# A change to a kernel

A Trainium2 kernel in raw Bass for eight cores. Each change is traced through the code before it is run; then its result is given, and at the end why.

## The inputs

The reference program's inputs, by name, type and shape, before any split over the cores:

~~~text
L0_attn_x: float32 [4, 4096, 1024]
L0_attn_wq: float32 [1024, 1024]
L0_attn_wk: float32 [256, 1024]
L0_attn_wv: float32 [256, 1024]
L0_attn_wo: float32 [1024, 1024]
L0_attn_q_norm_w: float32 [64]
L0_attn_k_norm_w: float32 [64]
L0_ffn_W_r: float32 [1024, 1024]
L0_ffn_W_k: float32 [1024, 1024]
L0_ffn_W_v: float32 [1024, 1024]
L0_ffn_mu_r: float32 [1024]
L0_ffn_mu_k: float32 [1024]
~~~

## The kernel

This version passes the check below. Parts that the changes do not touch are left out, as marked.

~~~python
import numpy as np
import concourse.bass as bass
import concourse.mybir as mybir
from concourse.bass_utils import run_bass_kernel_spmd
F32 = mybir.dt.float32
AF = mybir.ActivationFunctionType
ALU = mybir.AluOpType
D = 1024
NCH = 8
NH = 16
HD = 64
B, L = 4, 4096
CORE_T = 2048
HALO = 16
TILE = 512
NT = CORE_T // TILE
TT = TILE + HALO
BLOCKS = [(0, 112), (112, 112), (224, 112), (336, 112), (448, 64)]
NB = len(BLOCKS)
NSTEP = 2 * NB
NU = 11
NLOAD = 22
NEG = -1e30
SHIFT = 8.0
# ... lines 25 to 47 left out
KQ, QM, QL, F0, F1, R0, R1, O0, O1, W0, W1 = range(NU)
XN, XK, XR, AT, KA = range(5)
PROD = [XN, XN, XN, XK, XK, XR, XR, AT, AT, KA, KA]
LOADS = [[0, 1], [2, 3], [4], [6, 7], [8, 9], [10, 11], [12, 13], [14, 15], [16, 17], [18, 19], [20, 21]]
VLOAD = 5
def build_program():
    nc = bass.Bass("TRN2", target_bir_lowering=False, dynamic_dma_scratch_size=1024)
    xin = nc.dram_tensor("xin", [D, CORE_T + HALO], F32, kind="ExternalInput").ap()
    yout = nc.dram_tensor("yout", [D, CORE_T], F32, kind="ExternalOutput").ap()
    w_all = nc.dram_tensor("w_all", [NLOAD * 128, 2048], F32, kind="ExternalInput").ap()
    c_mask = nc.dram_tensor("c_mask", [128, 1792], F32, kind="ExternalInput").ap()
    c_blk = nc.dram_tensor("c_blk", [128, 128], F32, kind="ExternalInput").ap()
    c_selq = nc.dram_tensor("c_selq", [128, 64], F32, kind="ExternalInput").ap()
    c_selqt = nc.dram_tensor("c_selqt", [128, 256], F32, kind="ExternalInput").ap()
    c_vec = nc.dram_tensor("c_vec", [128, 32], F32, kind="ExternalInput").ap()
    sb = lambda name, shape: nc.alloc_sbuf_tensor(name, shape, F32).ap()
    pm = lambda name, shape: nc.alloc_psum_tensor(name, shape, F32).ap()
    xn = sb("xn", [128, NCH * TT])
    xry = sb("xry", [128, NCH * TILE])
    xkr = sb("xkr", [128, NCH * TILE])
    kact = sb("kact", [128, NCH * TILE])
    qbuf = sb("qbuf", [128, NCH * TILE])
    tbufs = [sb("tbuf0", [128, 4096]), sb("tbuf1", [128, 4096])]
    wslots = [sb("wslot0", [128, 3584]), sb("wslot1", [128, 3584]),
# ... lines 72 to 76 left out
    pbuf = sb("pbuf", [128, 2 * 1024])
    rden = sb("rden", [128, 448])
    ksq = sb("ksq", [128, 2 * TILE])
    khs = sb("khs", [128, 2 * HALO])
    bhd = sb("bhd", [128, 4 * HALO])
    qstd = sb("qstd", [128, TILE])
    sumx = sb("sumx", [128, TT])
    sumsq = sb("sumsq", [128, TT])
# ... lines 85 to 94 left out
    psN = pm("psN", [128, 512])
    psO = pm("psO", [128, 512])
    psD = [pm("psD0", [128, 512]), pm("psD1", [128, 512]), pm("psD2", [128, 512]), pm("psD3", [128, 512])]
    SCALE, EPS_LN, EPS_RMS, ZERO, FIRST = (vec[:, i:i + 1] for i in range(5))
    QNW, KNW = vec[:, 5:6], vec[:, 6:7]
    MUR = [vec[:, 8 + i:9 + i] for i in range(NCH)]
    MUK = [vec[:, 16 + i:17 + i] for i in range(NCH)]
    v3 = lambda ap, n: ap.rearrange("p (c t) -> p c t", t=n)
    ch = lambda buf, ci: buf[:, TILE * ci: TILE * ci + TILE]
    xnc = lambda ci, lo, n: xn[:, TT * ci + lo: TT * ci + lo + n]
    xn3, xry3, xkr3, kact3, qbuf3 = v3(xn, TT), v3(xry, TILE), v3(xkr, TILE), v3(kact, TILE), v3(qbuf, TILE)
    kbuf3, ct3, mask4 = v3(kbuf, TT), v3(pbuf, TILE), v3(mask, 448)
    RAW = {XN: xn3[:, :, HALO:TT], XK: xkr3, XR: xry3, AT: qbuf3, KA: kact3}
    def tparts(tt, prod):
        t4 = tbufs[(5 * tt + prod) % 2].rearrange("p (k c t) -> p k c t", k=4, c=4)
        t3 = t4[:, 2] if prod == XN else RAW[prod][:, 0:4, 256:512]
        return t4[:, 0], t4[:, 1], t3, t4[:, 3]
    sqparts = [kact, tbufs[1]]
    def quarter(j, row, col):
        tok = slice(256 * col, 256 * col + 256)
        if j == KQ:
            ktok = slice(HALO + 256 * col, HALO + 256 * col + 256)
            return [(0, 256, kbuf3[:, row:row + 1, ktok]), (256, 512, qbuf3[:, 4 * row:4 * row + 1, tok])]
        if j == QM:
            return [(0, 512, qbuf3[:, 4 * row + 1:4 * row + 3, tok])]
        if j == QL:
            return [(0, 256, qbuf3[:, 4 * row + 3:4 * row + 4, tok])]
        if j in (F0, F1):
            return [(0, 512, kact3[:, 4 * row + 2 * (j - F0):4 * row + 2 * (j - F0) + 2, tok])]
        if j in (R0, R1):
            return [(0, 512, xkr3[:, 4 * row + 2 * (j - R0):4 * row + 2 * (j - R0) + 2, tok])]
        return [(0, 512, ct3[:, 2 * row:2 * row + 2, tok])]
    width = lambda j: 256 * len(LOADS[j])
    sem = lambda name: nc.semaphore(name).__enter__()
    s_const, s_vec, s_init, s_x = sem("const"), sem("vec"), sem("init"), sem("x")
    s_x0 = [[sem("x0h%dc%d" % (h, i)) for i in range(NCH)] for h in range(2)]
    s_wa, s_sumx = sem("wa"), sem("sumx")
    s_w = [sem("w0"), sem("w1"), sem("w2"), sem("w3")]
    s_s12, s_s34 = sem("s12"), sem("s34")
    s_free = [sem("free%d" % i) for i in range(4)]
    s_p1, s_p6, s_p2, s_p7, s_p4, s_p3 = (sem(n) for n in ("p1", "p6", "p2", "p7", "p4", "p3"))
    s_p1c, s_p5, s_p5c = sem("p1c"), sem("p5"), sem("p5c")
    s_u2, s_c22, s_c11, s_c21 = sem("u2"), sem("c22"), sem("c11"), sem("c21")
    s_t = sem("tparts")
    s_xsq, s_sums, s_stat = sem("xsq"), sem("sums"), sem("stat")
    s_msq, s_var, s_std, s_xn = sem("msq"), sem("var"), sem("std"), sem("xn")
    s_lnsq, s_lnadd = sem("lnsq"), sem("lnadd")
    s_ksq, s_kss, s_kstd, s_kn = sem("ksq"), sem("kss"), sem("kstd"), sem("kn")
    s_bhd, s_kh, s_khsq, s_khss, s_khstd = sem("bhd"), sem("kh"), sem("khsq"), sem("khss"), sem("khstd")
    s_qsq, s_qss, s_qstd, s_qrec = sem("qsq"), sem("qss"), sem("qstd"), sem("qrec")
    s_bc, s_bco, s_qn = sem("bc"), sem("bco"), sem("qn")
    s_vmm, s_v, s_halo, s_xk, s_xr = sem("vmm"), sem("v"), sem("halo"), sem("xk"), sem("xr")
    s_ncopy, s_den = sem("ncopy"), sem("den")
    s_s, s_mask, s_exp, s_pv, s_att = sem("s"), sem("mask"), sem("exp"), sem("pv"), sem("att")
    s_kact, s_r = sem("kact"), sem("r")
    s_xres, s_post, s_y = sem("xres"), sem("post"), sem("y")
    PARTS = [(0, HALO + 256), (HALO + 256, 256)]
    PART_PS = [(psS[:, 0:HALO + 256], psS[:, 512:768 + HALO]), (psN[:, 0:256], psO[:, 0:256])]
    order = []
    for tt in range(NT):
        for j in range(NU):
            order += [("G1", tt, j), ("G2", tt, j), ("G3", tt, j)]
            if j == QL:
                order += [("V", tt, g) for g in range(5)] + [("BC", tt, c) for c in (0, 2, 4, 6)]
    BANK = {job: (i % 4, i // 4) for i, job in enumerate(order)}
    def sync_program(e):
        def load_w(tt, pos):
            n = NLOAD * tt + pos
            dst = wslots[n % 4][:, 0:2048]
            e.dma_start(out=dst, in_=w_all[128 * pos:128 * pos + 128, :]).then_inc(s_w[n % 4], 16)
        xin3 = xin.rearrange("(c p) t -> p c t", p=128)
        yout3 = yout.rearrange("(c p) t -> p c t", p=128)
        for h, (lo, n) in enumerate(PARTS):
            for ci in range(NCH):
                e.dma_start(out=xnc(ci, lo, n), in_=xin3[:, ci, lo:lo + n]).then_inc(s_x0[h][ci], 16)
                if h == 0 and ci == 0:
                    e.dma_start(out=vec[:, :], in_=c_vec[:, :]).then_inc(s_vec, 16)
        for n in range(2):
# ... lines 173 to 181 left out
        for tt in range(NT):
            u = NU * tt
            cols = slice(TILE * tt, TILE * tt + TILE)
            e.wait_ge(s_p3, u + KQ + 1)
            if tt == 0:
# ... lines 187 to 195 left out
            load_w(tt, 9)
            e.wait_ge(s_p3, u + F0 + 1)
            load_w(tt, 10)
            load_w(tt, 11)
            if tt + 1 < NT:
                e.wait_ge(s_halo, tt + 1)
                e.dma_start(out=xn3[:, :, HALO:TT],
                            in_=xin3[:, :, HALO + TILE * (tt + 1):HALO + TILE * (tt + 2)]).then_inc(s_x, 16)
            e.wait_ge(s_p3, u + F1 + 1)
            load_w(tt, 12)
            load_w(tt, 13)
# ... lines 207 to 211 left out
            load_w(tt, 17)
            e.dma_start(out=xry3, in_=xin3[:, :, HALO + TILE * tt:HALO + TILE * (tt + 1)]).then_inc(s_xres, 16)
            e.wait_ge(s_p3, u + O0 + 1)
            load_w(tt, 18)
# ... lines 216 to 219 left out
            for w in range(2):
# ... lines 221 to 228 left out
                for col in range(2):
                    e.wait_ge(s_post, 10 * tt + 6 + 3 * w + col)
                    lo = TILE * tt + 256 * col
                    e.dma_start(out=yout3[:, st, lo:lo + 256],
                                in_=xry3[:, st, 256 * col:256 * col + 256]).then_inc(s_y, 16)
        e.wait_ge(s_y, 96 * NT)
    def tensor_program(e):
        def bank(job):
            b, n = BANK[job]
            if n > 0:
                e.wait_ge(s_free[b], n)
            return psD[b]
        def product(tt, j, group, quad, rhs, first):
            ps = psD[BANK[group, tt, j][0]]
            for i, pos in enumerate(LOADS[j]):
                slot = wslots[(NLOAD * tt + pos) % 4]
                for c in range(4):
                    mm = e.matmul(ps[:, 256 * i:256 * i + 256],
                                  slot[:, 512 * quad + 128 * c:512 * quad + 128 * c + 128], rhs[:, c, :],
                                  start=(first and i == 0 and c == 0), stop=(c == 3), skip_group_check=True)
            return mm
        def front(tt, j):
            prod = PROD[j]
            bank(("G1", tt, j))
            if tt == 0 and j == KQ:
                e.wait_ge(s_wa, 32)
            else:
                for pos in LOADS[j]:
                    n = NLOAD * tt + pos
                    e.wait_ge(s_w[n % 4], 16 * (n // 4 + 1))
            if j == KQ:
                e.wait_ge(s_xn, 2 * tt + 1)
            elif j == F0:
                e.wait_ge(s_xk, tt + 1)
            elif j == R0:
                e.wait_ge(s_xr, tt + 1)
            elif j == O0:
                e.wait_ge(s_att, NB * tt + NB)
            elif j == W0:
                e.wait_ge(s_kact, 4 * tt + 4)
            product(tt, j, "G1", QA11, RAW[prod][:, 0:4, 0:256], True).then_inc(s_p1, 1)
        def weighed(tt, j):
            return (NLOAD - 1) * tt + LOADS[j][-1] + (1 if j <= QL else 0)
        def p5(tt, j):
            bank(("G3", tt, j))
            e.wait_ge(s_s12, weighed(tt, j))
            e.wait_ge(s_t, 4 * (5 * tt + PROD[j]) + 1)
            product(tt, j, "G3", QS1, tparts(tt, PROD[j])[0], True).then_inc(s_p5, 1)
        def p6(tt, j):
            e.wait_ge(s_p1c, NU * tt + j + 1)
            e.wait_ge(s_t, 4 * (5 * tt + PROD[j]) + 2)
            product(tt, j, "G2", QS2, tparts(tt, PROD[j])[1], False).then_inc(s_p6, 1)
        def p2(tt, j):
            if j == KQ:
                e.wait_ge(s_xn, 2 * tt + 2)
            e.wait_ge(s_p1c, NU * tt + j + 1)
            product(tt, j, "G1", QA12, RAW[PROD[j]][:, 4:8, 0:256], False).then_inc(s_p2, 1)
        def p7(tt, j):
            e.wait_ge(s_u2, NU * tt + j + 1)
            e.wait_ge(s_t, 4 * (5 * tt + PROD[j]) + 3)
            e.wait_ge(s_s34, weighed(tt, j))
            product(tt, j, "G2", QS3, tparts(tt, PROD[j])[2], False).then_inc(s_p7, 1)
        def p4(tt, j):
            e.wait_ge(s_c22, NU * tt + j + 1)
            e.wait_ge(s_t, 4 * (5 * tt + PROD[j]) + 4)
            product(tt, j, "G2", QA22, tparts(tt, PROD[j])[3], False).then_inc(s_p4, 1)
        def p3(tt, j):
            e.wait_ge(s_p5c, NU * tt + j + 1)
            product(tt, j, "G3", QS4, RAW[PROD[j]][:, 4:8, 256:512], False).then_inc(s_p3, 1)
        def values_mm(tt, g):
            qoff, qlen = BLOCKS[g]
            ps = bank(("V", tt, g))
            n = NLOAD * tt + VLOAD
            wv = wslots[n % 4]
            if g == 0:
                e.wait_ge(s_w[n % 4], 16 * (n // 4 + 1))
            for ci in range(NCH):
                mm = e.matmul(ps[0:qlen + HALO, 0:256], xnc(ci, qoff, qlen + HALO),
                              wv[:, 256 * ci:256 * ci + 256], start=(ci == 0), stop=(ci == NCH - 1))
            mm.then_inc(s_vmm, 1)
        def scores(tt, st):
            qoff, qlen = BLOCKS[st // 2]
            kw, pair = qlen + HALO, st % 2
            if st == 0:
                e.wait_ge(s_qn, 8 * tt + 8)
                e.wait_ge(s_kn, tt + 1)
            if tt + st > 0:
                e.wait_ge(s_mask, NSTEP * tt + st)
            for par in range(2):
                q4 = qbuf3[64 * par:64 * par + 64, pair:8:2, qoff:qoff + qlen]
                mm = e.matmul(psS[0:kw, 512 * par:512 * par + 4 * qlen],
                              kbuf[64 * par:64 * par + 64, TT * pair + qoff:TT * pair + qoff + kw],
                              q4, start=True, stop=True)
            mm.then_inc(s_s, 1)
        def weigh(tt, st):
            qoff, qlen = BLOCKS[st // 2]
            kw, pair = qlen + HALO, st % 2
            e.wait_ge(s_exp, NSTEP * tt + st + 1)
            if st == 0:
                e.wait_ge(s_v, tt + 1)
            if tt + st > 0:
                e.wait_ge(s_ncopy, NSTEP * tt + st)
            for par in range(2):
                p4 = pbuf[0:kw, 1024 * (st % 2) + 448 * par:1024 * (st % 2) + 448 * par + 4 * qlen]
                mm = e.matmul(psN[64 * par:64 * par + 64, 0:4 * qlen],
                              vbuf[0:kw, 256 * (st // 2) + 128 * pair + 64 * par:256 * (st // 2) + 128 * pair + 64 * par + 64],
                              p4, start=True, stop=True)
            mm.then_inc(s_pv, 1)
            if pair == 1:
                if tt + st > 1:
                    e.wait_ge(s_att, NB * tt + st // 2)
                for par in range(2):
                    for k in range(2):
                        g = 32 * (2 * par + k)
                        mm = e.matmul(psO[g:g + 32, 0:4 * qlen], ones32[0:kw, :],
                                      pbuf[0:kw, 1024 * k + 448 * par:1024 * k + 448 * par + 4 * qlen],
                                      start=True, stop=True)
                mm.then_inc(s_den, 1)
        def attend(tt, st):
            if st + 1 < NSTEP:
                scores(tt, st + 1)
            weigh(tt, st)
        e.wait_ge(s_init, 1)
        for i in range(4):
            e.matmul(psD[BANK["G2", 0, KQ][0]][:, 128 * i:128 * i + 128], onesd[:, :], onesd[:, :],
                     start=(i == 0), stop=(i == 3), skip_group_check=True)
        for h, (lo, n) in enumerate(PARTS):
            for ci in range(NCH):
                e.wait_ge(s_xsq, NCH * h + ci + 1)
                e.matmul(PART_PS[h][1], onesd[:, :], sqparts[h][:, n * ci:n * ci + n],
                         start=(ci == 0), stop=(ci == NCH - 1))
            e.wait_ge(s_sumx, h + 1)
            e.matmul(PART_PS[h][0], onesd[:, :], sumx[:, lo:lo + n], start=True, stop=True).then_inc(s_stat, 1)
        front(0, KQ)
        for tt in range(NT):
            if tt == 0:
                p2(tt, KQ)
                slot = wslots[0]
                e.wait_ge(s_bhd, 1)
                for i, (quad, rhs) in enumerate(((QA11, xn3[:, 0:4, 0:HALO]), (QA12, xn3[:, 4:8, 0:HALO]))):
                    for c in range(4):
                        e.matmul(psN[:, 0:HALO], slot[:, 512 * quad + 128 * c:512 * quad + 128 * c + 128],
                                 rhs[:, c, :], start=(i == 0 and c == 0), stop=(i == 1 and c == 3))
                e.wait_ge(s_s12, 1)
                for i, (quad, rhs) in enumerate(((QS1, xn3[:, 0:4, 0:HALO]), (QA22, v3(bhd, HALO)))):
                    for c in range(4):
                        mm = e.matmul(psO[:, 0:HALO], slot[:, 512 * quad + 128 * c:512 * quad + 128 * c + 128],
                                      rhs[:, c, :], start=(i == 0 and c == 0), stop=(i == 1 and c == 3))
                mm.then_inc(s_kh, 1)
# ... lines 378 to 425 left out
            for i in range(4):
                ps = [psS[:, 0:512], psS[:, 512:1024], psN[:, :], psO[:, :]][i]
                e.matmul(ps, selqt[32 * i:32 * i + 32, 128:256], qstd[32 * i:32 * i + 32, :],
                         start=True, stop=True).then_inc(s_bco, 1)
# ... lines 430 to 474 left out
            if tt + 1 < NT:
                e.wait_ge(s_sums, tt + 1)
                e.matmul(psN[:, :], onesd[:, :], sumx[:, HALO:TT], start=True, stop=True)
                e.matmul(psO[:, :], onesd[:, :], sumsq[:, HALO:TT], start=True, stop=True).then_inc(s_stat, 1)
            p4(tt, O0)
            p3(tt, O0)
# ... lines 481 to 491 left out
    def vector_program(e):
        def bcast(row, n):
            return row.unsqueeze(1).broadcast_to([128, n, row.shape[1]])
        def c22(tt, j):
            n, b = NU * tt + j, BANK["G2", tt, j][0]
            if j > O0:
                e.drain()
            e.wait_ge(s_p7, n + 1)
            e.wait_ge(s_p5c, n + 1)
            for lo, hi, dst in quarter(j, 1, 1):
                op = e.tensor_tensor(dst, v3(psD[b][:, lo:hi], 256), v3(p5bufs[n % 2][:, lo:hi], 256), op=ALU.add)
            op.then_inc(s_c22, 1)
        def c12(tt, j):
            n, b = NU * tt + j, BANK["G3", tt, j][0]
            e.wait_ge(s_p3, n + 1)
            for lo, hi, dst in quarter(j, 0, 1):
                op = e.tensor_tensor(dst, v3(psD[b][:, lo:hi], 256), v3(u2bufs[n % 2][:, lo:hi], 256), op=ALU.add)
            op.then_inc(s_free[b], 1)
        def t12(tt, prod):
            raw, (t1, t2, _, _) = RAW[prod], tparts(tt, prod)
            e.tensor_tensor(t1, raw[:, 0:4, 256:512], raw[:, 0:4, 0:256], op=ALU.subtract).then_inc(s_t, 1)
            e.drain()
            e.tensor_tensor(t2, raw[:, 4:8, 256:512], t1, op=ALU.subtract).then_inc(s_t, 1)
        def t3(tt, prod):
            raw = RAW[prod]
            e.tensor_tensor(tparts(tt, prod)[2], raw[:, 4:8, 256:512], raw[:, 0:4, 256:512],
                            op=ALU.subtract).then_inc(s_t, 1)
        def t4(tt, prod):
            _, t2, _, t4_ = tparts(tt, prod)
            e.drain()
            e.tensor_tensor(t4_, RAW[prod][:, 4:8, 0:256], t2, op=ALU.subtract).then_inc(s_t, 1)
        def shift_diff(c):
            e.tensor_tensor(xry3[:, c:c + 2, :], xn3[:, c:c + 2, HALO:TT], xn3[:, c:c + 2, HALO - 1:TT - 1],
                            op=ALU.subtract)
        def mix(dst, mu, ci):
            return e.scalar_tensor_tensor(ch(dst, ci), ch(xry, ci), mu[ci], xnc(ci, HALO - 1, TILE),
                                          op0=ALU.mult, op1=ALU.add)
        def k_reciprocal(i):
            e.reciprocal(ksq[:, 256 * i:256 * i + 256], ksq[:, 256 * i:256 * i + 256])
        def v_copy(tt, g):
            b, n = BANK["V", tt, g]
            kw = BLOCKS[g][1] + HALO
            e.wait_ge(s_vmm, 5 * tt + g + 1)
            e.tensor_copy(vbuf[0:kw, 256 * g:256 * g + 256], psD[b][0:kw, 0:256]).then_inc(s_free[b], 1)
        def add_mask(tt, st):
            qlen = BLOCKS[st // 2][1]
            kw, pair = qlen + HALO, st % 2
            e.wait_ge(s_s, NSTEP * tt + st + 1)
            if tt + st > 1:
                e.wait_ge(s_den, NB * tt + st // 2)
            if st < 2 and tt > 0:
                e.wait_ge(s_post, 10 * tt)
            for par in range(2):
                sc = v3(psS[0:kw, 512 * par:512 * par + 4 * qlen], qlen)
                mk = v3(mask[0:kw, 896 * pair + 448 * par:896 * pair + 448 * par + 448], 112)[:, :, 0:qlen]
                pb = v3(pbuf[0:kw, 1024 * (st % 2) + 448 * par:1024 * (st % 2) + 448 * par + 4 * qlen], qlen)
                op = e.scalar_tensor_tensor(pb, sc, SCALE[0:kw, :], mk, op0=ALU.mult, op1=ALU.add)
            op.then_inc(s_mask, 1)
        def normalise(tt, b):
            qoff, qlen = BLOCKS[b]
            e.wait_ge(s_den, NB * tt + b + 1)
            e.wait_ge(s_ncopy, NSTEP * tt + 2 * b + 2)
            e.reciprocal(rden[:, 0:4 * qlen], psO[:, 0:4 * qlen])
            e.drain()
            for k in range(2):
                for row in range(0, 128, 32):
                    g = 64 * (row // 64) + 32 * k
                    q = qbuf3[row:row + 32, k:8:2, qoff:qoff + qlen]
                    op = e.tensor_tensor(q, q, v3(rden[g:g + 32, 0:4 * qlen], qlen), op=ALU.mult)
            op.then_inc(s_att, 1)
        def post_o(tt, j):
            if j == O0:
                e.wait_ge(s_xres, 16 * (tt + 1))
            e.drain()
            for row in range(2):
                y = xry3[:, 4 * row + 2 * (j - O0):4 * row + 2 * (j - O0) + 2, :]
                e.tensor_tensor(y, y, ct3[:, 2 * row:2 * row + 2, :], op=ALU.add).then_inc(s_post, 1)
        def post_w(tt, j, row, lo, hi):
            e.wait_ge(s_r, 4 * tt + 4)
            e.wait_ge(s_c11 if row == 0 else s_c21, 4 * tt + 2 + j - W0 + 1)
            e.drain()
            st = slice(4 * row + 2 * (j - W0), 4 * row + 2 * (j - W0) + 2)
            c = ct3[:, 2 * row:2 * row + 2, lo:hi]
            e.tensor_tensor(c, c, xkr3[:, st, lo:hi], op=ALU.mult)
            e.drain()
            e.tensor_tensor(xry3[:, st, lo:hi], xry3[:, st, lo:hi], c, op=ALU.add).then_inc(s_post, 1)
        def sums_x(i):
            x3, s3 = xn3[:, :, HALO:TT], v3(ksq, TILE)
            if i == 0:
                e.tensor_tensor(s3, x3[:, 0:2, :], x3[:, 2:4, :], op=ALU.add)
            elif i < 3:
                e.drain()
                e.tensor_tensor(s3, s3, x3[:, 2 + 2 * i:4 + 2 * i, :], op=ALU.add)
            else:
                e.drain()
                e.tensor_tensor(sumx[:, HALO:TT], ch(ksq, 0), ch(ksq, 1), op=ALU.add)
        def ln_variance(n, ps, lo, hi):
            e.wait_ge(s_msq, n)
            e.scalar_tensor_tensor(lnb[:, lo:hi], ps, EPS_LN, lna[:, lo:hi],
                                   op0=ALU.add, op1=ALU.subtract).then_inc(s_var, 1)
        def ln_centre(c0, c1, ps, lo, hi):
            x = xn3[:, c0:c1, lo:hi]
            e.tensor_tensor(x, x, bcast(ps, c1 - c0), op=ALU.subtract)
        def ln_reciprocal(n, lo, hi):
            e.wait_ge(s_std, n)
            e.reciprocal(lnb[:, lo:hi], lna[:, lo:hi])
        def ln_scale(c0, c1, lo, hi):
            x = xn3[:, c0:c1, lo:hi]
            return e.tensor_tensor(x, x, bcast(lnb[:, lo:hi], c1 - c0), op=ALU.mult)
        e.memset(onesd[:, :], 1.0 / float(D))
        e.memset(ones32[:, :], 1.0).then_inc(s_init, 1)
# ... lines 603 to 613 left out
        e.drain()
        e.tensor_tensor(v3(bhd, HALO), xn3[:, 4:8, 0:HALO], xn3[:, 0:4, 0:HALO], op=ALU.subtract).then_inc(s_bhd, 1)
        ln_reciprocal(2, l1, TT)
        e.drain()
        ln_scale(0, 8, l1, TT)
        e.drain()
        t12(0, XN)
        t3(0, XN)
        t4(0, XN)
        for tt in range(NT):
            c22(tt, KQ)
            if tt > 0:
                e.wait_ge(s_y, 96 * tt)
            shift_diff(0)
            shift_diff(2)
            shift_diff(4)
            e.drain()
            mix(xkr, MUK, 0)
            c12(tt, KQ)
            shift_diff(6)
            mix(xkr, MUK, 1)
            e.drain()
            for ci in range(2, 6):
                mix(xkr, MUK, ci)
            c22(tt, QM)
            for ci in range(6, 8):
                op = mix(xkr, MUK, ci)
            op.then_inc(s_xk, 1)
            e.wait_ge(s_kstd, tt + 1)
            k_reciprocal(0)
            c12(tt, QM)
            c22(tt, QL)
            c12(tt, QL)
            v_copy(tt, 0)
            k_reciprocal(1)
            v_copy(tt, 1)
            k_reciprocal(2)
            k_reciprocal(3)
            if tt == 0:
                e.wait_ge(s_khstd, 1)
                e.reciprocal(khs[:, :], khs[:, :])
                e.drain()
                e.scalar_tensor_tensor(kbuf3[:, :, 0:HALO], kbuf3[:, :, 0:HALO], KNW,
                                       v3(khs, HALO), op0=ALU.mult, op1=ALU.mult)
            e.drain()
            e.scalar_tensor_tensor(kbuf3[:, :, HALO:TT], kbuf3[:, :, HALO:TT], KNW,
                                   v3(ksq, TILE), op0=ALU.mult, op1=ALU.mult).then_inc(s_kn, 1)
            v_copy(tt, 2)
            e.wait_ge(s_qstd, tt + 1)
            e.reciprocal(qstd[:, :], qstd[:, :]).then_inc(s_qrec, 1)
            v_copy(tt, 3)
            t12(tt, XK)
            v_copy(tt, 4)
            e.drain().then_inc(s_v, 1)
            for i in range(4):
                b = BANK["BC", tt, 2 * i][0]
                e.wait_ge(s_bc, 4 * tt + i + 1)
                e.scalar_tensor_tensor(ch(qbuf, 2 * i), ch(qbuf, 2 * i), QNW, psD[b][:, :],
                                       op0=ALU.mult, op1=ALU.mult).then_inc(s_free[b], 1)
            e.drain().then_inc(s_qn, 4)
            for i in range(4):
                ps = [psS[:, 0:512], psS[:, 512:1024], psN[:, :], psO[:, :]][i]
                e.wait_ge(s_bco, 4 * tt + i + 1)
                e.scalar_tensor_tensor(ch(qbuf, 2 * i + 1), ch(qbuf, 2 * i + 1), QNW, ps,
                                       op0=ALU.mult, op1=ALU.mult).then_inc(s_qn, 1)
            t3(tt, XK)
            t4(tt, XK)
            add_mask(tt, 0)
            mix(xry, MUR, 0)
            mix(xry, MUR, 1)
            add_mask(tt, 1)
            c22(tt, F0)
            add_mask(tt, 2)
            normalise(tt, 0)
            mix(xry, MUR, 2)
            mix(xry, MUR, 3)
            c12(tt, F0)
            add_mask(tt, 3)
            mix(xry, MUR, 4)
            mix(xry, MUR, 5)
            add_mask(tt, 4)
            normalise(tt, 1)
            mix(xry, MUR, 6)
            mix(xry, MUR, 7).then_inc(s_xr, 1)
            e.drain()
            e.tensor_copy(xn3[:, :, 0:HALO], xn3[:, :, TILE:TT]).then_inc(s_halo, 1)
            c22(tt, F1)
            add_mask(tt, 5)
            t12(tt, XR)
            add_mask(tt, 6)
            normalise(tt, 2)
            t3(tt, XR)
            t4(tt, XR)
            c12(tt, F1)
            add_mask(tt, 7)
            add_mask(tt, 8)
            normalise(tt, 3)
            c22(tt, R0)
            add_mask(tt, 9)
            c12(tt, R0)
            normalise(tt, 4)
            e.drain()
            t12(tt, AT)
            t3(tt, AT)
            c22(tt, R1)
            if tt + 1 < NT:
                e.wait_ge(s_x, 16 * (tt + 1))
                for i in range(4):
                    sums_x(i)
            else:
                t4(tt, AT)
            if tt + 1 < NT:
                e.wait_ge(s_lnsq, 2 * tt + 1)
                e.drain()
                e.tensor_tensor(ksq[:, :], pbuf[:, 0:1024], pbuf[:, 1024:2048], op=ALU.add).then_inc(s_lnadd, 1)
            c12(tt, R1)
            if tt + 1 < NT:
                e.wait_ge(s_lnsq, 2 * tt + 2)
                e.tensor_tensor(pbuf[:, 0:1024], pbuf[:, 0:1024], pbuf[:, 1024:2048], op=ALU.add)
                e.drain()
                e.tensor_tensor(ksq[:, :], ksq[:, :], pbuf[:, 0:1024], op=ALU.add)
            if tt + 1 < NT:
                e.drain()
                e.tensor_tensor(sumsq[:, HALO:TT], ch(ksq, 0), ch(ksq, 1), op=ALU.add).then_inc(s_sums, 1)
                t4(tt, AT)
            e.wait_ge(s_kact, 4 * tt + 4)
            t12(tt, KA)
            c22(tt, O0)
            t3(tt, KA)
            if tt + 1 < NT:
                ln_variance(tt + 3, psO[:, :], HALO, TT)
            t4(tt, KA)
            c12(tt, O0)
            e.wait_ge(s_c11, 4 * tt + 1)
# ... lines 748 to 764 left out
            for j in (W0, W1):
                if j == W1:
                    if tt + 1 < NT:
                        t12(tt + 1, XN)
                        t3(tt + 1, XN)
                        t4(tt + 1, XN)
                    c22(tt, j)
                post_w(tt, j, 1, 0, 512)
# ... lines 773 to 775 left out
    def scalar_program(e):
        def p1_copy(tt, j):
            w = width(j)
            b, n = BANK["G2", tt, j]
            e.wait_ge(s_p1, NU * tt + j + 1)
            if n > 0:
                e.wait_ge(s_free[b], n)
            e.copy(psD[b][:, 0:w], psD[BANK["G1", tt, j][0]][:, 0:w]).then_inc(s_p1c, 1)
        def p5_copy(tt, j):
            w, n = width(j), NU * tt + j
            e.wait_ge(s_p5, n + 1)
            if n > 1:
                e.wait_ge(s_c22, n - 1)
            e.copy(p5bufs[n % 2][:, 0:w], psD[BANK["G3", tt, j][0]][:, 0:w]).then_inc(s_p5c, 1)
        def u2(tt, j):
            w, n = width(j), NU * tt + j
            e.wait_ge(s_p6, n + 1)
            if n > 1:
                b, k = BANK["G3", (n - 2) // NU, (n - 2) % NU]
                e.wait_ge(s_free[b], k + 1)
            e.copy(u2bufs[n % 2][:, 0:w], psD[BANK["G2", tt, j][0]][:, 0:w]).then_inc(s_u2, 1)
        def c11(tt, j):
            b = BANK["G1", tt, j][0]
            e.wait_ge(s_p2, NU * tt + j + 1)
            if j == O0 and tt + 1 < NT:
                e.wait_ge(s_sums, tt + 1)
            if j > O0:
                e.wait_ge(s_post, 10 * tt + (2, 4, 7)[j - O1])
            for lo, hi, dst in quarter(j, 0, 0):
                op = e.copy(dst, v3(psD[b][:, lo:hi], 256))
            op.then_inc(s_free[b], 1)
            if j >= O0:
                e.drain().then_inc(s_c11, 1)
        def c21(tt, j):
            b = BANK["G2", tt, j][0]
            e.wait_ge(s_p4, NU * tt + j + 1)
            for lo, hi, dst in quarter(j, 1, 0):
                op = e.copy(dst, v3(psD[b][:, lo:hi], 256))
            op.then_inc(s_free[b], 1)
            if j >= O0:
                e.drain().then_inc(s_c21, 1)
        def finished(tt, j):
            b, n = BANK["G3", tt, j]
            e.wait_ge(s_free[b], n + 1)
            e.drain()
        def exps(tt, st):
            qlen = BLOCKS[st // 2][1]
            kw = qlen + HALO
            e.wait_ge(s_mask, NSTEP * tt + st + 1)
            pb = v3(pbuf[0:kw, 1024 * (st % 2):1024 * (st % 2) + 896], 448)[:, :, 0:4 * qlen]
            bias = FIRST if tt == 0 and st < 2 else ZERO
            e.activation(pb, pb, AF.Exp, bias=bias[0:kw, :]).then_inc(s_exp, 1)
        def take(tt, st):
            qoff, qlen = BLOCKS[st // 2]
            e.wait_ge(s_pv, NSTEP * tt + st + 1)
            e.copy(qbuf3[:, st % 2:8:2, qoff:qoff + qlen], v3(psN[:, 0:4 * qlen], qlen)).then_inc(s_ncopy, 1)
        def square_relu(tt, j):
            finished(tt, j)
            for row in range(2):
                k = kact3[:, 4 * row + 2 * (j - F0):4 * row + 2 * (j - F0) + 2, :]
                e.activation(k, k, AF.Relu)
                e.drain()
                e.activation(k, k, AF.Square).then_inc(s_kact, 1)
        def sigmoid(tt, j):
            finished(tt, j)
            for row in range(2):
                r = xkr3[:, 4 * row + 2 * (j - R0):4 * row + 2 * (j - R0) + 2, :]
                e.activation(r, r, AF.Sigmoid).then_inc(s_r, 1)
        def ln_square(n, ps, lo, hi):
            e.wait_ge(s_stat, n)
            e.activation(lna[:, lo:hi], ps, AF.Square).then_inc(s_msq, 1)
        def ln_std(n, lo, hi):
            e.wait_ge(s_var, n)
            e.activation(lna[:, lo:hi], lnb[:, lo:hi], AF.Sqrt).then_inc(s_std, 1)
        for h, (lo, n) in enumerate(PARTS):
            for ci in range(NCH):
                e.wait_ge(s_x0[h][ci], 16)
                e.activation(sqparts[h][:, n * ci:n * ci + n], xnc(ci, lo, n), AF.Square).then_inc(s_xsq, 1)
                if h == 1 and ci == 1:
                    ln_square(1, PART_PS[0][0], 0, PARTS[0][1])
                elif h == 1 and ci == 4:
                    ln_std(1, 0, PARTS[0][1])
        ln_square(2, PART_PS[1][0], PARTS[1][0], TT)
# ... lines 859 to 861 left out
        for tt in range(NT):
# ... lines 863 to 866 left out
            c21(tt, KQ)
            finished(tt, KQ)
            e.activation(v3(ksq, TILE), kbuf3[:, :, HALO:TT], AF.Square).then_inc(s_ksq, 1)
            if tt == 0:
                e.wait_ge(s_kh, 1)
                for ko in range(2):
                    ps = (psN, psO)[ko]
                    e.copy(kbuf[:, TT * ko:TT * ko + HALO], ps[:, 0:HALO])
                    op = e.activation(khs[:, HALO * ko:HALO * ko + HALO], ps[:, 0:HALO], AF.Square)
                op.then_inc(s_khsq, 1)
            e.activation(kact3[:, 0:8:4, :], qbuf3[:, 0:8:4, :], AF.Square).then_inc(s_qsq, 1)
            p5_copy(tt, QM)
            u2(tt, QM)
# ... lines 880 to 886 left out
            c21(tt, QM)
            finished(tt, QM)
            for row in range(2):
                st = slice(4 * row + 1, 4 * row + 3)
                op = e.activation(kact3[:, st, :], qbuf3[:, st, :], AF.Square)
            op.then_inc(s_qsq, 1)
            p5_copy(tt, QL)
            u2(tt, QL)
            c11(tt, QL)
            c21(tt, QL)
            finished(tt, QL)
            e.activation(kact3[:, 3:8:4, :], qbuf3[:, 3:8:4, :], AF.Square).then_inc(s_qsq, 1)
            e.wait_ge(s_qss, tt + 1)
            e.activation(qstd[:, :], psN[:, :], AF.Sqrt, bias=EPS_RMS).then_inc(s_qstd, 1)
            p1_copy(tt, F0)
            exps(tt, 0)
            p5_copy(tt, F0)
            u2(tt, F0)
            c11(tt, F0)
            take(tt, 0)
            exps(tt, 1)
            p1_copy(tt, F1)
            take(tt, 1)
            exps(tt, 2)
            c21(tt, F0)
            take(tt, 2)
            exps(tt, 3)
            square_relu(tt, F0)
            p5_copy(tt, F1)
            u2(tt, F1)
            take(tt, 3)
            exps(tt, 4)
            c11(tt, F1)
            take(tt, 4)
            exps(tt, 5)
            p1_copy(tt, R0)
            c21(tt, F1)
            take(tt, 5)
            exps(tt, 6)
            square_relu(tt, F1)
            take(tt, 6)
            exps(tt, 7)
            p5_copy(tt, R0)
            u2(tt, R0)
            c11(tt, R0)
            take(tt, 7)
            exps(tt, 8)
            p1_copy(tt, R1)
            take(tt, 8)
            exps(tt, 9)
            c21(tt, R0)
            take(tt, 9)
            sigmoid(tt, R0)
            if tt + 1 < NT:
                e.wait_ge(s_s, NSTEP * tt + NSTEP)
                e.copy(kbuf3[:, :, 0:HALO], kbuf3[:, :, TILE:TT])
                e.wait_ge(s_x, 16 * (tt + 1))
                e.wait_ge(s_den, NB * tt + NB)
                e.activation(v3(pbuf, TILE), xn3[:, 0:4, HALO:TT], AF.Square).then_inc(s_lnsq, 1)
            p5_copy(tt, R1)
            u2(tt, R1)
            c11(tt, R1)
            p1_copy(tt, O0)
            c21(tt, R1)
            if tt + 1 < NT:
                e.wait_ge(s_lnadd, tt + 1)
                e.activation(v3(pbuf, TILE), xn3[:, 4:8, HALO:TT], AF.Square).then_inc(s_lnsq, 1)
            sigmoid(tt, R1)
            p5_copy(tt, O0)
# ... lines 956 to 978 left out
    def gpsimd_program(e):
        def weight_sums(n, first, second):
            a11, a12, a22, a21, s1, s2, s4 = (wslots[n % 4][:, 512 * i:512 * i + 512] for i in range(7))
            if first:
                e.tensor_tensor(s1, a21, a22, op=ALU.add)
                e.drain()
                e.tensor_tensor(s2, s1, a11, op=ALU.subtract).then_inc(s_s12, 1)
            if second:
                e.tensor_tensor(a21, a11, a21, op=ALU.subtract)
                e.drain()
                e.tensor_tensor(s4, a12, s2, op=ALU.subtract).then_inc(s_s34, 1)
        for h, (lo, n) in enumerate(PARTS):
            for ci in range(1, NCH):
                if ci == 1:
                    e.wait_ge(s_x0[h][0], 16)
                e.wait_ge(s_x0[h][ci], 16)
                e.drain()
                op = e.tensor_tensor(sumx[:, lo:lo + n], xnc(0, lo, n) if ci == 1 else sumx[:, lo:lo + n],
                                     xnc(ci, lo, n), op=ALU.add)
            op.then_inc(s_sumx, 1)
        e.wait_ge(s_wa, 32)
# ... lines 1000 to 1004 left out
        for tt in range(NT):
            for pos in range(2 if tt == 0 else 0, NLOAD):
                if pos == VLOAD:
                    continue
# ... lines 1009 to 1011 left out
    with nc.Block() as block:
# ... lines 1013 to 1016 left out
        block.gpsimd(gpsimd_program)
    return nc
_NC_CACHE = [None]
def kernel(L0_attn_x, L0_attn_wq, L0_attn_wk, L0_attn_wv, L0_attn_wo,
# ... lines 1021 to 1023 left out
    def units(w, half):
        w = np.asarray(w, dtype=np.float32)
        out = []
        for u in range(half // 128):
            quads = [w[r * half + 128 * u:r * half + 128 * u + 128, 512 * c:512 * c + 512]
                     for r, c in ((0, 0), (0, 1), (1, 1), (1, 0))]
            q = np.stack([a.T.reshape(4, 128, 128) for a in quads])
            out.append(q.transpose(2, 0, 1, 3).reshape(128, 2048))
        return out
# ... lines 1033 to 1038 left out
    for c in range(8):
# ... lines 1040 to 1050 left out
        vec[:, 5] = np.tile(np.asarray(L0_attn_q_norm_w, dtype=np.float32), 2)
        vec[:, 6] = np.tile(np.asarray(L0_attn_k_norm_w, dtype=np.float32), 2)
# ... lines 1053 to 1069 left out
~~~

## The check

Each version is built for the chip and then run in the instruction-level simulator with its race detector on. The run must end, and the outputs must be finite and agree with the reference within bounds. A version can fail by a data race, a semaphore race, a deadlock, NaN or inf, wrong values, a read of memory that it has not written, or a refusal by the build. The simulator fills memory that was never written with NaN and refuses most reads of bytes that still belong to an earlier tile.

## Change 1, to the kernel above

~~~diff
--- before.py
+++ after.py
@@ -144,7 +144,7 @@
     s_qsq, s_qss, s_qstd, s_qrec = sem("qsq"), sem("qss"), sem("qstd"), sem("qrec")
     s_bc, s_bco, s_qn = sem("bc"), sem("bco"), sem("qn")
     s_vmm, s_v, s_halo, s_xk, s_xr = sem("vmm"), sem("v"), sem("halo"), sem("xk"), sem("xr")
-    s_ncopy, s_den = sem("ncopy"), sem("den")
+    s_ncopy, s_den, s_rec = sem("ncopy"), sem("den"), sem("rec")
     s_s, s_mask, s_exp, s_pv, s_att = sem("s"), sem("mask"), sem("exp"), sem("pv"), sem("att")
     s_kact, s_r = sem("kact"), sem("r")
     s_xres, s_post, s_y = sem("xres"), sem("post"), sem("y")
@@ -336,7 +336,7 @@
             mm.then_inc(s_pv, 1)
             if pair == 1:
                 if tt + st > 1:
-                    e.wait_ge(s_att, NB * tt + st // 2)
+                    e.wait_ge(s_rec, NB * tt + st // 2)
                 for par in range(2):
                     for k in range(2):
                         g = 32 * (2 * par + k)
@@ -547,18 +547,21 @@
                 pb = v3(pbuf[0:kw, 1024 * (st % 2) + 448 * par:1024 * (st % 2) + 448 * par + 4 * qlen], qlen)
                 op = e.scalar_tensor_tensor(pb, sc, SCALE[0:kw, :], mk, op0=ALU.mult, op1=ALU.add)
             op.then_inc(s_mask, 1)
-        def normalise(tt, b):
+        def denominators(tt, b):
+            qlen = BLOCKS[b][1]
+            e.drain()
+            e.wait_ge(s_den, NB * tt + b + 1)
+            e.reciprocal(rden[:, 0:4 * qlen], psO[:, 0:4 * qlen]).then_inc(s_rec, 1)
+        def normalise(tt, b, k):
             qoff, qlen = BLOCKS[b]
-            e.wait_ge(s_den, NB * tt + b + 1)
-            e.wait_ge(s_ncopy, NSTEP * tt + 2 * b + 2)
-            e.reciprocal(rden[:, 0:4 * qlen], psO[:, 0:4 * qlen])
-            e.drain()
-            for k in range(2):
-                for row in range(0, 128, 32):
-                    g = 64 * (row // 64) + 32 * k
-                    q = qbuf3[row:row + 32, k:8:2, qoff:qoff + qlen]
-                    op = e.tensor_tensor(q, q, v3(rden[g:g + 32, 0:4 * qlen], qlen), op=ALU.mult)
-            op.then_inc(s_att, 1)
+            e.wait_ge(s_ncopy, NSTEP * tt + 2 * b + k + 1)
+            e.drain()
+            for row in range(0, 128, 32):
+                g = 64 * (row // 64) + 32 * k
+                q = qbuf3[row:row + 32, k:8:2, qoff:qoff + qlen]
+                op = e.tensor_tensor(q, q, v3(rden[g:g + 32, 0:4 * qlen], qlen), op=ALU.mult)
+            if k == 1:
+                op.then_inc(s_att, 1)
         def post_o(tt, j):
             if j == O0:
                 e.wait_ge(s_xres, 16 * (tt + 1))
@@ -642,7 +645,12 @@
             e.wait_ge(s_kstd, tt + 1)
             k_reciprocal(0)
             c12(tt, QM)
+            for ci in range(4):
+                mix(xry, MUR, ci)
             c22(tt, QL)
+            for ci in range(4, 8):
+                op = mix(xry, MUR, ci)
+            op.then_inc(s_xr, 1)
             c12(tt, QL)
             v_copy(tt, 0)
             k_reciprocal(1)
@@ -665,6 +673,7 @@
             t12(tt, XK)
             v_copy(tt, 4)
             e.drain().then_inc(s_v, 1)
+            e.tensor_copy(xn3[:, :, 0:HALO], xn3[:, :, TILE:TT]).then_inc(s_halo, 1)
             for i in range(4):
                 b = BANK["BC", tt, 2 * i][0]
                 e.wait_ge(s_bc, 4 * tt + i + 1)
@@ -678,40 +687,40 @@
                                        op0=ALU.mult, op1=ALU.mult).then_inc(s_qn, 1)
             t3(tt, XK)
             t4(tt, XK)
+            t12(tt, XR)
             add_mask(tt, 0)
-            mix(xry, MUR, 0)
-            mix(xry, MUR, 1)
+            t3(tt, XR)
+            t4(tt, XR)
             add_mask(tt, 1)
             c22(tt, F0)
             add_mask(tt, 2)
-            normalise(tt, 0)
-            mix(xry, MUR, 2)
-            mix(xry, MUR, 3)
+            denominators(tt, 0)
+            normalise(tt, 0, 0)
             c12(tt, F0)
             add_mask(tt, 3)
-            mix(xry, MUR, 4)
-            mix(xry, MUR, 5)
+            normalise(tt, 0, 1)
             add_mask(tt, 4)
-            normalise(tt, 1)
-            mix(xry, MUR, 6)
-            mix(xry, MUR, 7).then_inc(s_xr, 1)
-            e.drain()
-            e.tensor_copy(xn3[:, :, 0:HALO], xn3[:, :, TILE:TT]).then_inc(s_halo, 1)
+            denominators(tt, 1)
+            normalise(tt, 1, 0)
             c22(tt, F1)
             add_mask(tt, 5)
-            t12(tt, XR)
+            normalise(tt, 1, 1)
             add_mask(tt, 6)
-            normalise(tt, 2)
-            t3(tt, XR)
-            t4(tt, XR)
+            denominators(tt, 2)
+            normalise(tt, 2, 0)
             c12(tt, F1)
             add_mask(tt, 7)
+            normalise(tt, 2, 1)
             add_mask(tt, 8)
-            normalise(tt, 3)
+            denominators(tt, 3)
             c22(tt, R0)
+            normalise(tt, 3, 0)
             add_mask(tt, 9)
+            normalise(tt, 3, 1)
             c12(tt, R0)
-            normalise(tt, 4)
+            denominators(tt, 4)
+            normalise(tt, 4, 0)
+            normalise(tt, 4, 1)
             e.drain()
             t12(tt, AT)
             t3(tt, AT)
@@ -794,6 +803,8 @@
                 b, k = BANK["G3", (n - 2) // NU, (n - 2) % NU]
                 e.wait_ge(s_free[b], k + 1)
             e.copy(u2bufs[n % 2][:, 0:w], psD[BANK["G2", tt, j][0]][:, 0:w]).then_inc(s_u2, 1)
+        def evacuate(j):
+            return AF.Relu if j in (F0, F1) else AF.Copy
         def c11(tt, j):
             b = BANK["G1", tt, j][0]
             e.wait_ge(s_p2, NU * tt + j + 1)
@@ -802,7 +813,7 @@
             if j > O0:
                 e.wait_ge(s_post, 10 * tt + (2, 4, 7)[j - O1])
             for lo, hi, dst in quarter(j, 0, 0):
-                op = e.copy(dst, v3(psD[b][:, lo:hi], 256))
+                op = e.activation(dst, v3(psD[b][:, lo:hi], 256), evacuate(j))
             op.then_inc(s_free[b], 1)
             if j >= O0:
                 e.drain().then_inc(s_c11, 1)
@@ -810,7 +821,7 @@
             b = BANK["G2", tt, j][0]
             e.wait_ge(s_p4, NU * tt + j + 1)
             for lo, hi, dst in quarter(j, 1, 0):
-                op = e.copy(dst, v3(psD[b][:, lo:hi], 256))
+                op = e.activation(dst, v3(psD[b][:, lo:hi], 256), evacuate(j))
             op.then_inc(s_free[b], 1)
             if j >= O0:
                 e.drain().then_inc(s_c21, 1)
@@ -829,13 +840,13 @@
             qoff, qlen = BLOCKS[st // 2]
             e.wait_ge(s_pv, NSTEP * tt + st + 1)
             e.copy(qbuf3[:, st % 2:8:2, qoff:qoff + qlen], v3(psN[:, 0:4 * qlen], qlen)).then_inc(s_ncopy, 1)
-        def square_relu(tt, j):
-            finished(tt, j)
-            for row in range(2):
-                k = kact3[:, 4 * row + 2 * (j - F0):4 * row + 2 * (j - F0) + 2, :]
-                e.activation(k, k, AF.Relu)
-                e.drain()
-                e.activation(k, k, AF.Square).then_inc(s_kact, 1)
+        def square_relu(tt, j, row):
+            if row == 0:
+                finished(tt, j)
+            k = kact3[:, 4 * row + 2 * (j - F0):4 * row + 2 * (j - F0) + 2, :]
+            e.activation(k[:, :, 256:512], k[:, :, 256:512], AF.Relu)
+            e.drain()
+            e.activation(k, k, AF.Square).then_inc(s_kact, 1)
         def sigmoid(tt, j):
             finished(tt, j)
             for row in range(2):
@@ -911,7 +922,8 @@
             c21(tt, F0)
             take(tt, 2)
             exps(tt, 3)
-            square_relu(tt, F0)
+            square_relu(tt, F0, 0)
+            square_relu(tt, F0, 1)
             p5_copy(tt, F1)
             u2(tt, F1)
             take(tt, 3)
@@ -923,11 +935,12 @@
             c21(tt, F1)
             take(tt, 5)
             exps(tt, 6)
-            square_relu(tt, F1)
             take(tt, 6)
             exps(tt, 7)
+            square_relu(tt, F1, 0)
             p5_copy(tt, R0)
             u2(tt, R0)
+            square_relu(tt, F1, 1)
             c11(tt, R0)
             take(tt, 7)
             exps(tt, 8)
~~~

### Trace

1. The hunks, in order.
   - `s_rec` is a new semaphore.
   - `weigh` waits on `s_rec` instead of `s_att` before rewriting psO.
   - `normalise` splits into `denominators` (psO to rden, increments `s_rec`) and `normalise(tt, b, k)` (qbuf chunks of parity k; `s_att` at k=1).
   - `mix(xry, MUR, ..)` and its `s_xr` move up around `c22(tt, QL)`.
   - The xn halo copy with `s_halo` moves up behind `s_v`.
   - `t12/t3/t4(tt, XR)` move around `add_mask(tt, 0)`, and the DVE attention sequence is reordered.
   - `c11`/`c21` use `activation` with Relu (F0, F1) or Copy.
   - `square_relu` takes a row and applies Relu only to columns 256:512. The F1 calls move behind `exps(tt, 7)`.

2. psO handshake. PE writes psO when pair is 1, at st=1,3,5,7,9, after `s_rec >= NB*tt + st//2`.
   - tt=0: st=1 has no wait; st=3 needs 1; st=9 needs 4. tt=1: st=1 needs 5.
   - `denominators` increments once per b, five per tile, and b=0 gives 1.
   - The only post-`s_den` reader of psO in these hunks is that reciprocal, and the increment sits on it. Releasing psO before the multiplies is sound, because the multiplies read rden.
   - psO at the tile end is rewritten by the LN sums after `s_sums`, which DVE raises after `denominators(tt, 4)`. No bank clash follows.

3. Can rden be overwritten while still in use? The DVE order is den0, n00, n01, den1, n10, n11, den2, n20, n21, den3, n30, n31, den4, n40, n41, with masks and copies between. Both multiplies of b precede den b+1, and `denominators` starts with `e.drain()`. Read after write: the Trainium skill's VectorE page says a same-engine read-after-write needs more than program order. `normalise` drains after its wait, so n00 and n01 see finished rden.

4. qbuf. `take(tt, st)` raises `s_ncopy` to 10tt+st+1, and st=2b+k gives the waited value: b=0,k=0 needs 1; b=4,k=1 needs 10.
   - Could n00 touch data that `take(tt, 1)` or `scores` still uses? n00 writes even chunks in columns 0:112. take 1 writes odd chunks, and later scores read later columns or odd chunks. The accesses are disjoint.
   - `s_att` is raised by the last k=1 multiply, after all k=0 multiplies on the same engine, five per tile. `front(O0)` waits for 5tt+5, which still matches.

5. Operand quadrants. `q` at row 96 with rden at 64 (k=0) is two SBUF inputs in different quadrants, the hang shape on the VectorE page.
   - Within a call the first input's quadrant changes each row, so the next instruction is held.
   - After n00 comes `c12` with its SBUF input at partition 0, against quadrant 3: held. After n10 comes `c22` with p5bufs; after n20, `c12`; after n30, `add_mask` with SCALE. All start at quadrant 0. n40 is followed by a drain.
   - Every exposure is broken.

6. Early xry mixes. `shift_diff` fills xry before the second `e.drain()` of the tile, so the mixes read settled data.
   - Does any `mix(xkr, ..)` still need unmixed xry? Chunks 6 and 7 are issued after `c22(tt, QM)`, before `mix(xry, MUR, 0)`. These are earlier reads in the same in-order queue, and the VectorE page has the next op start only once the pipe is empty.
   - `s_xr` sits on chunk 7, once per tile, matching `e.wait_ge(s_xr, tt + 1)`.
   - Older DMA reads of xry are excluded by `s_y` before `shift_diff`.

7. XR parts. `tparts(tt, XR)` uses tbufs[(5tt+2)%2], the buffer of XN (5tt). Its PE readers are p5, p6, p7 and p4 of KQ, QM and QL.
   - DVE has passed `c12(tt, QL)`, which waits for `s_p3`. p7(QL) is covered by the earlier `c22(tt, QL)`.
   - p4(QL) is issued in left-out lines. In the printed O0 pair p4 precedes p3, and ACT's `c21(QL)` precedes `finished(QL)` and the Square that leads through `s_qss` to `s_qstd`, which DVE awaits before this point. p4(QL) is therefore done.
   - `t3` overwrites xry3[0:4, 256:512] in place. t1 has already read it, and the PE raw reads use [0:4, 0:256], [4:8, 0:256] and [4:8, 256:512].
   - `s_t` keeps its order: XN, XK complete, then XR.

8. Halo copy. It writes xn columns 0:16. Readers include `values_mm` of group 0, finished because `v_copy(tt, 4)` waited for `s_vmm` 5tt+5; the K-halo matmuls at tt=0, already consumed through `s_khstd`; and column 15 in `shift_diff` and the mixes, older on DVE with a drain between. The next xn load waits on `s_halo` and on `s_p3` of F0. The moved mixes and t-parts of XN finished before that drain, so the load overwrites nothing pending.

9. Relu at evacuation. For F0, c11 writes rows-0 columns 0:256 and c21 rows-1 columns 0:256, both now rectified. c22 and c12 write columns 256:512 raw, and `square_relu` rectifies exactly those.
   - c11 and c21 destinations are not inputs to u2 or c22, which read PSUM, so no partial sum is clipped.
   - `finished` waits for c12, behind c22 on DVE, and drains ACT, covering both rows. The F1 row 1 call later needs no second wait.
   - Relu-to-Square keeps its drain. `s_kact` totals four. Activation from fp32 PSUM to SBUF is legal, and Copy is a known activation form.

10. Deadlock walk, middle of a tile.
    - DVE reaches am4, which needs `s_den` 5tt+2. That needs weigh 3: exp 3 (ACT, before `square_relu(F0, 0)`), ncopy 3 and rec 5tt+1. All are already available.
    - n10 needs take 2. c22(F1) needs u2(F1), behind F0's square_relu, which needs only c12(F0), done before am3.
    - n11 needs take 3; den2 needs weigh 5, fed by am5 and take 4; n20 needs take 4.
    - c12(F1) comes before am7, so `finished(F1)` behind exps 7 cannot block am7.
    - am8 needs weigh 7 and rec 3: present. den3 then gives rec 4 before c22(R0), and c22(R0) needs p7(R0), fed by u2(R0) behind `square_relu(F1, 0)`, already releasable.
    - n30 needs take 6, n31 take 7, n40 and n41 takes 8 and 9. Each wait is no stronger than the old combined one at an equal or earlier point. The PE interleaving is in left-out lines 378 to 474, but no moved DVE step waits on a later PE step than before.

11. Weighing. No fault follows from the printed lines. The riskiest new access is the PE rewrite of psO before the multiplies; `.then_inc(s_rec, 1)` on the reciprocal with the drain at the head of `denominators` closes it. Next is the XR parts in XN's buffer, closed by `c12(tt, QL)` and the `s_qstd` chain. The forecast is a pass, with residual doubt in the unseen PE order.

Verdict before the run: it passes the check (chance of passing: 86 in 100).

### Result

The version passed the check.

## Why change 1 passed

A near version failed with a data race:

~~~text
RaceCondition: Single-core race (core 0)
WRITE(rden) without proper synchronization with prior op READ(rden) which is DVE instruction #92, but this WRITE is only synchronized with DVE instructions through #90.
Prior Instruction I-4201 : DVE TensorTensor out=[dt.float32@qbuf_set+131584:[[4096, 32], [1024, 4], [1, 112]]] in=[dt.float32@qbuf_set+131584:[[4096, 32], [1024, 4], [1, 112]], dt.float32@rden_set+14336:[[448, 32], [1, 448]]] op=AluOpType.mult 
Current Instruction I-4209 : DVE Reciprocal out=[dt.float32@rden_set:[[448, 128], [1, 448]]] in=[dt.float32@psO_set:[[512, 128], [1, 448]]]  update:S[rec]++1
~~~

From that version to this one:

~~~diff
--- before.py
+++ after.py
@@ -550,4 +550,5 @@
         def denominators(tt, b):
             qlen = BLOCKS[b][1]
+            e.drain()
             e.wait_ge(s_den, NB * tt + b + 1)
             e.reciprocal(rden[:, 0:4 * qlen], psO[:, 0:4 * qlen]).then_inc(s_rec, 1)
~~~

The split could most easily have broken at rden. Before the change, `weigh` waited on `s_att`, which the last multiply of a block raises. That multiply therefore came before the psO matmuls, before `s_den`, and so before the next `e.reciprocal(rden[...])`. With the wait on `s_rec`, raised by the reciprocal itself, `s_den` no longer says that the previous block's multiplies have read rden. The `e.drain()` at the head of `denominators` restores that order.

The near version lacks only this drain. In its message, rden offset 14336 = 32 × 448 is partition 32. The qbuf offset 131584 = 32 × 4096 + 512 is row 32, chunk 1, column 0. The reader is thus the k=1 multiply of block 0 on row 32. The writer is the block 1 reciprocal, the next one in the DVE order: between the two stand the call's last two multiplies, `add_mask(tt, 4)` and the wait in `denominators`, which fits I-4201 to I-4209. These have waits but no drain, and none of the waits depends on the block 0 k=1 multiplies. The k=1 call's own drain stands before its multiplies, which fits ordering only through #90 with the read at #92.

The deciding rule comes from the message: a later DVE write must be ordered after an earlier DVE read, and queue order is not accepted.

On a chip. No chip run of this version is shown, and a pass in the simulator leaves that open.

The trace in hindsight. The forecast was right. Step 3 decided it: it asked whether rden is overwritten while in use and cited the drain. It did not notice that the `s_att` to `s_den` chain had given this order before.

Step 11 ties "the drain at the head of `denominators`" to the psO rewrite. The true fact is that `.then_inc(s_rec, 1)` orders psO, while the drain protects rden.

Step 6 closes a read-then-write with "the next op start only once the pipe is empty". The VectorE page adds that an op that is not held starts earlier, and the message rejects queue order. Chunks 0 to 5 likely have the `s_c22` chain, whose PE order is left out. Chunks 6 and 7 have a printed one: `c12(tt, QM)` raises `s_free`, ACT's `finished(tt, QM)` waits for it before `p5_copy(tt, QL)`, and `c22(tt, QL)` waits for that copy's `s_p5c` before the mixes that rewrite these chunks.

Step 10 also rested on left-out PE order, and the pass settles it for the simulator only. Step 7 did not need that order, because the printed `c21(tt, QL)` waits for `s_p4` and leads to the `s_qstd` that DVE awaits.

To carry over. When a buffer-release semaphore is moved from a block's last instruction to an earlier one, list every other buffer that the old wait ordered indirectly, and check that a drain on the same engine, or a wait that depends on the last read, now stands between that read and the next write.
